# Rebalancing of the attention and layer-norm side work across engines, spread-out weight-mean steps, and a different queue for the FFN hidden-state stores

A Trainium2 kernel in raw Bass for eight cores, reviewed for correctness before it was run.

## The reference

~~~python
import numpy as np
import jax
import jax.numpy as jnp
def _softmax(x, axis=-1):
    return jax.nn.softmax(x, axis=axis)
def _gelu(x):
    return jax.nn.gelu(x, approximate=True)
def _silu(x):
    return jax.nn.silu(x)
def _sigmoid(x):
    return jax.nn.sigmoid(x)
def _layernorm(x, axis=-1, eps=1e-5):
    m = jnp.mean(x, axis=axis, keepdims=True)
    v = jnp.var(x, axis=axis, keepdims=True)
    return (x - m) / jnp.sqrt(v + eps)
def _scatter_add(tgt, idx, src, axis=0):
    return tgt.at[idx].add(src)
def _segment_sum(src, seg, n):
    return jax.ops.segment_sum(src, seg, n)
kernel_name = 'mk_seq_preln_d1_jaxref_2048_b43df5'
def setup_inputs(seed: int = 0):
    np.random.seed(seed)
    _w = jnp.asarray
    def _L0_attn_setup():
        import jax, jax.numpy as jnp
        import numpy as np
        D_MODEL = 2048
        NUM_HEADS = 16
        D_HEAD = D_MODEL // NUM_HEADS
        ROPE_THETA = 10000.0
        MAX_SEQ_LEN = 2048
        NEG_INF = -1e+30
        def _rope_tables(seq_len):
            pos = jnp.arange(seq_len, dtype=jnp.float32)[:, None]
            i = jnp.arange(0, D_HEAD, 2, dtype=jnp.float32)
            freqs = 1.0 / ROPE_THETA ** (i / D_HEAD)
            angles = pos * freqs
            return (jnp.cos(angles), jnp.sin(angles))
        def _apply_rope(x, cos, sin):
            x1 = x[..., 0::2]
            x2 = x[..., 1::2]
            r1 = x1 * cos - x2 * sin
            r2 = x1 * sin + x2 * cos
            return jnp.stack([r1, r2], axis=-1).reshape(x.shape)
        key = jax.random.key(seed)
        ks = jax.random.split(key, 5)
        b, s = (2, 2048)
        scale = 1.0 / np.sqrt(D_MODEL)
        return {'x': jax.random.normal(ks[0], (b, s, D_MODEL), jnp.float32), 'Wq': jax.random.normal(ks[1], (D_MODEL, D_MODEL), jnp.float32) * scale, 'bq': jnp.zeros((D_MODEL,), jnp.float32), 'Wk': jax.random.normal(ks[2], (D_MODEL, D_MODEL), jnp.float32) * scale, 'bk': jnp.zeros((D_MODEL,), jnp.float32), 'Wv': jax.random.normal(ks[3], (D_MODEL, D_MODEL), jnp.float32) * scale, 'bv': jnp.zeros((D_MODEL,), jnp.float32), 'Wo': jax.random.normal(ks[4], (D_MODEL, D_MODEL), jnp.float32) * scale, 'bo': jnp.zeros((D_MODEL,), jnp.float32)}
    _L0_attn_in = _L0_attn_setup()
    def _L0_ffn_setup():
        import jax, jax.numpy as jnp
        import numpy as np
        EPS = 1e-05
        def _weight_quant(w):
            scale = jnp.clip(jnp.mean(jnp.abs(w)), EPS, None)
            wq = jnp.clip(jnp.round(w / scale), -1.0, 1.0) * scale
            return w + jax.lax.stop_gradient(wq - w)
        def _act_quant(x):
            scale = 127.0 / jnp.clip(jnp.max(jnp.abs(x), axis=-1, keepdims=True), EPS, None)
            xq = jnp.clip(jnp.round(x * scale), -128.0, 127.0) / scale
            return x + jax.lax.stop_gradient(xq - x)
        def _bitlinear(x, w):
            return jnp.einsum('...i,oi->...o', _act_quant(x), _weight_quant(w))
        key = jax.random.key(seed)
        k1, k2, k3, k4 = jax.random.split(key, 4)
        d_model, d_ffn = (2048, 8192)
        B, S = (4, 2048)
        x = jax.random.normal(k1, (B, S, d_model), dtype=jnp.float32)
        w_gate = jax.random.normal(k2, (d_ffn, d_model), dtype=jnp.float32) * d_model ** (-0.5)
        w_up = jax.random.normal(k3, (d_ffn, d_model), dtype=jnp.float32) * d_model ** (-0.5)
        w_down = jax.random.normal(k4, (d_model, d_ffn), dtype=jnp.float32) * d_ffn ** (-0.5)
        return {'x': x, 'w_gate': w_gate, 'w_up': w_up, 'w_down': w_down}
    _L0_ffn_in = _L0_ffn_setup()
    _d = {
        "L0_attn_x": _L0_attn_in["x"],
        "L0_attn_Wq": _L0_attn_in["Wq"],
        "L0_attn_bq": _L0_attn_in["bq"],
        "L0_attn_Wk": _L0_attn_in["Wk"],
        "L0_attn_bk": _L0_attn_in["bk"],
        "L0_attn_Wv": _L0_attn_in["Wv"],
        "L0_attn_bv": _L0_attn_in["bv"],
        "L0_attn_Wo": _L0_attn_in["Wo"],
        "L0_attn_bo": _L0_attn_in["bo"],
        "L0_ffn_w_gate": _L0_ffn_in["w_gate"],
        "L0_ffn_w_up": _L0_ffn_in["w_up"],
        "L0_ffn_w_down": _L0_ffn_in["w_down"],
    }
    _x0 = _d["L0_attn_x"]
    _d["L0_attn_x"] = jax.random.normal(jax.random.fold_in(jax.random.key(seed), 1), (4, 4096, 2048), dtype=_x0.dtype)
    del _x0
    return _d
def reference(L0_attn_x, L0_attn_Wq, L0_attn_bq, L0_attn_Wk, L0_attn_bk, L0_attn_Wv, L0_attn_bv, L0_attn_Wo, L0_attn_bo, L0_ffn_w_gate, L0_ffn_w_up, L0_ffn_w_down):
    def _L0_attn_ref(x, Wq, bq, Wk, bk, Wv, bv, Wo, bo):
        import jax, jax.numpy as jnp
        import numpy as np
        D_MODEL = 2048
        NUM_HEADS = 16
        D_HEAD = D_MODEL // NUM_HEADS
        ROPE_THETA = 10000.0
        MAX_SEQ_LEN = 2048
        NEG_INF = -1e+30
        def _rope_tables(seq_len):
            pos = jnp.arange(seq_len, dtype=jnp.float32)[:, None]
            i = jnp.arange(0, D_HEAD, 2, dtype=jnp.float32)
            freqs = 1.0 / ROPE_THETA ** (i / D_HEAD)
            angles = pos * freqs
            return (jnp.cos(angles), jnp.sin(angles))
        def _apply_rope(x, cos, sin):
            x1 = x[..., 0::2]
            x2 = x[..., 1::2]
            r1 = x1 * cos - x2 * sin
            r2 = x1 * sin + x2 * cos
            return jnp.stack([r1, r2], axis=-1).reshape(x.shape)
        b, s, _ = x.shape
        q = x @ Wq.T + bq
        k = x @ Wk.T + bk
        v = x @ Wv.T + bv
        def split(t):
            return t.reshape(b, s, NUM_HEADS, D_HEAD).transpose(0, 2, 1, 3)
        q, k, v = (split(q), split(k), split(v))
        cos, sin = _rope_tables(s)
        q = _apply_rope(q, cos, sin)
        k = _apply_rope(k, cos, sin)
        scores = jnp.einsum('bhqd,bhkd->bhqk', q, k) / jnp.sqrt(jnp.float32(D_HEAD))
        causal = jnp.tril(jnp.ones((s, s), dtype=bool))
        scores = jnp.where(causal[None, None], scores, NEG_INF)
        attn = jax.nn.softmax(scores, axis=-1)
        out = jnp.einsum('bhqk,bhkd->bhqd', attn, v)
        out = out.transpose(0, 2, 1, 3).reshape(b, s, D_MODEL)
        return out @ Wo.T + bo
    def _L0_ffn_ref(x, w_gate, w_up, w_down):
        import jax, jax.numpy as jnp
        import numpy as np
        EPS = 1e-05
        def _weight_quant(w):
            scale = jnp.clip(jnp.mean(jnp.abs(w)), EPS, None)
            wq = jnp.clip(jnp.round(w / scale), -1.0, 1.0) * scale
            return w + jax.lax.stop_gradient(wq - w)
        def _act_quant(x):
            scale = 127.0 / jnp.clip(jnp.max(jnp.abs(x), axis=-1, keepdims=True), EPS, None)
            xq = jnp.clip(jnp.round(x * scale), -128.0, 127.0) / scale
            return x + jax.lax.stop_gradient(xq - x)
        def _bitlinear(x, w):
            return jnp.einsum('...i,oi->...o', _act_quant(x), _weight_quant(w))
        gate = _bitlinear(x, w_gate)
        up = _bitlinear(x, w_up)
        return _bitlinear(jax.nn.silu(gate) * up, w_down)
    x = L0_attn_x
    x = x + _L0_attn_ref(_layernorm(x, axis=-1), L0_attn_Wq, L0_attn_bq, L0_attn_Wk, L0_attn_bk, L0_attn_Wv, L0_attn_bv, L0_attn_Wo, L0_attn_bo)
    x = x + _L0_ffn_ref(_layernorm(x, axis=-1), L0_ffn_w_gate, L0_ffn_w_up, L0_ffn_w_down)
    return x
~~~

## The kernel before

This version passed the check below.

Parts that the change does not touch are left out, as marked.

~~~python
import numpy as np
from contextlib import ExitStack
import concourse.bass as bass
import concourse.mybir as mybir
from concourse.bass_utils import run_bass_kernel_spmd
F32 = mybir.dt.float32
BF16 = mybir.dt.bfloat16
FP8 = mybir.dt.float8e4
I32 = mybir.dt.int32
AF = mybir.ActivationFunctionType
ALU = mybir.AluOpType
AX = mybir.AxisListType
D = 2048
S = 4096
NH = 16
DH = 128
DF = 8192
OWN = 2048
NIC = D // 128
NW_OWN = OWN // 512
NW_KV = S // 512
NKB = S // 128
TWO_PI = 2.0 * np.pi
CH = float(np.round(TWO_PI * 2 ** 11) * 2.0 ** -11)
CM = float(np.round((TWO_PI - CH) * 2 ** 25) * 2.0 ** -25)
CL = float(np.round((TWO_PI - CH - CM) * 2 ** 39) * 2.0 ** -39)
CR = float(np.float32(TWO_PI - CH - CM - CL))
IH = float(np.float32(1.0 / TWO_PI))
IL = float(np.float32(1.0 / TWO_PI - IH))
PH = float(np.float32(np.pi / 2))
PM2 = float(np.float32(np.pi / 2 - PH))
PL2 = float(np.float32(np.pi / 2 - PH - PM2))
PIM = float(np.nextafter(np.float32(np.pi), np.float32(0.0)))
MAGIC = float(3 * 2 ** 51)
RND = float(3 * 2 ** 22)
SCALE = float(np.float32(1.0 / np.sqrt(128.0)))
# ... lines 37 to 43 left out
class Rec:
    FUSE = ("tensor_tensor", "tensor_scalar", "scalar_tensor_tensor", "tensor_copy",
# ... lines 46 to 86 left out
def build_program(upto=99):
    nc = bass.Bass("TRN2", target_bir_lowering=False)
    d_xkv = nc.dram_tensor("xkv", [S, D], F32, kind="ExternalInput")
    d_WqT = nc.dram_tensor("WqT", [D, D], F32, kind="ExternalInput")
    d_WkT = nc.dram_tensor("WkT", [D, D], F32, kind="ExternalInput")
    d_WvT = nc.dram_tensor("WvT", [D, D], F32, kind="ExternalInput")
    d_WoT = nc.dram_tensor("WoT", [D, D], F32, kind="ExternalInput")
    d_bqT = nc.dram_tensor("bqT", [128, NH], F32, kind="ExternalInput")
    d_bkT = nc.dram_tensor("bkT", [128, NH], F32, kind="ExternalInput")
    d_bqS = nc.dram_tensor("bqS", [128, NH], F32, kind="ExternalInput")
    d_bkS = nc.dram_tensor("bkS", [128, NH], F32, kind="ExternalInput")
    d_bvb = nc.dram_tensor("bvb", [128, D], F32, kind="ExternalInput")
    d_bob = nc.dram_tensor("bob", [128, D], F32, kind="ExternalInput")
    d_wgT = nc.dram_tensor("wgT", [D, DF], F32, kind="ExternalInput")
    d_wuT = nc.dram_tensor("wuT", [D, DF], F32, kind="ExternalInput")
    d_wdT = nc.dram_tensor("wdT", [DF, D], F32, kind="ExternalInput")
    d_qpos = nc.dram_tensor("qpos", [1, OWN], F32, kind="ExternalInput")
    d_pos = nc.dram_tensor("pos", [1, NKB + 128], F32, kind="ExternalInput")
    d_kpos = nc.dram_tensor("kpos", [128, NKB], F32, kind="ExternalInput")
    d_jcol = nc.dram_tensor("jcol", [128, 1], F32, kind="ExternalInput")
    d_sgn = nc.dram_tensor("sgn", [128, 1], F32, kind="ExternalInput")
    d_ident = nc.dram_tensor("ident", [128, 128], F32, kind="ExternalInput")
    d_out = nc.dram_tensor("out", [OWN, D], F32, kind="ExternalOutput")
    d_xlnkv = nc.dram_tensor("xlnkv", [S, D], BF16)
    d_qT = nc.dram_tensor("qTd", [D, OWN], BF16)
    d_kT = nc.dram_tensor("kTd", [D, S], BF16)
    d_v = nc.dram_tensor("vd", [NH, 128, NKB, 128], BF16)
    d_x1 = nc.dram_tensor("x1d", [OWN, D], F32)
    d_xint = nc.dram_tensor("xintd", [OWN, D], BF16)
    d_h = nc.dram_tensor("hd", [NW_OWN, DF // 512, 128, 2048], F32)
    d_w0 = nc.dram_tensor("w0d", [16, 128, 1024], FP8)
    d_wdt = nc.dram_tensor("wdtd", [4, 8, 128, 4096], FP8)
    Y = Rec("sync")
    T = Rec("tensor")
    V = Rec("vector")
    Sc = Rec("scalar")
    G = Rec("gpsimd")
    RECS = [Y, T, V, Sc, G]
    st = ExitStack()
    sems = []
    def mksem(name):
        s = Sem(st.enter_context(nc.semaphore(name)), name)
        sems.append(s)
        return s
    sT = mksem("sT")
    sV = mksem("sV")
    sS = mksem("sS")
    sG = mksem("sG")
    dm = {n: mksem("d_" + n) for n in
          ["misc", "x0", "x1", "xt0", "xt1", "w0", "st0", "st1", "q0", "q1",
           "kv0", "kv1", "c0", "c1", "h0", "h1", "o0", "o1", "p0", "p1",
           "g0", "g1", "u0", "u1", "dd0", "dd1", "wr0", "wr1", "wr2", "tn0",
           "tn1", "wa0", "wa1", "wb0", "wb1", "gx0", "gx1", "gs0", "gs1", "gi",
           "W0", "W1", "W2", "xl0", "xl1", "xl2", "ls0", "ls1", "bv", "bv1", "bv2", "kv2", "kv3", "tw", "ts", "wg0", "wg1", "wg2", "wg3", "l0", "l1", "l2", "wd0", "wd1", "wd2", "wd3",
           "xi0", "xi1", "xi2", "xi3", "ob0", "ob1", "ob2", "ob3", "vs0", "vs1", "vs2", "vs3",
           "r0", "r1", "r2"] + [f"t{w}" for w in range(8)]}
    def wait(rec, *toks):
        for sem, val in toks:
            if val > rec.seen.get(sem.name, 0):
                rec.seen[sem.name] = val
                rec.wait_ge(sem.h, val)
    def barrier_all():
        for r in RECS:
            wait(r, *[(s, s.v) for s in sems])
    sb = lambda name, shape, dt: st.enter_context(nc.sbuf_tensor(name, shape, dt))
    g_ones_row = sb("g_ones_row", [1, 128], F32)
    g_ones_col = sb("g_ones_col", [128, 1], F32)
    g_ident = sb("g_ident", [128, 128], BF16)
    g_sxinv = sb("g_sxinv", [128, NW_OWN * 4], F32)
    g_rec127 = sb("g_rec127", [128, 1], F32)
    g_hamax = sb("g_hamax", [128, NW_OWN * 4], F32)
    wstats = {}
    for mi in range(3):
        wstats[mi] = (sb(f"p4a_swn{mi}", [128, 1], F32),
                      sb(f"p4a_tau{mi}", [128, 1], F32),
                      sb(f"p4a_ntau{mi}", [128, 1], F32))
    pA = st.enter_context(ExitStack())
    sbA = lambda name, shape, dt: pA.enter_context(nc.sbuf_tensor(name, shape, dt))
    g_mask2 = sbA("g_mask2", [128, 256], BF16)
    g_onesb = sbA("g_onesb", [128, 128], BF16)
    g_negB = sbA("g_negB", [128, NH], F32)
    g_wtot = sbA("g_wtot", [128, 8], F32)
    att = sbA("att", [128, 32768], BF16)
    p01 = st.enter_context(ExitStack())
    sb01 = lambda name, shape, dt: p01.enter_context(nc.sbuf_tensor(name, shape, dt))
# ... lines 172 to 183 left out
    big = [st.enter_context(nc.psum_tensor(f"big{i}", [128, 1024], F32)) for i in range(2)]
    pb = [big[i // 2][:, (i % 2) * 512:(i % 2 + 1) * 512] for i in range(4)]
    pb += [st.enter_context(nc.psum_tensor(f"pb{i}", [128, 512], F32))[:] for i in (4, 5)]
    prel = [(sT, 0)] * 8
    def vop(meth, *a, **k):
        wait(V, (sV, sV.v))
        return sV.inc(getattr(V, meth)(*a, **k))
    def sop(meth, *a, **k):
        wait(Sc, (sS, sS.v))
        return sS.inc(getattr(Sc, meth)(*a, **k))
    def gop(meth, *a, **k):
        wait(G, (sG, sG.v))
        return sG.inc(getattr(G, meth)(*a, **k))
    def top(meth, *a, **k):
        return sT.inc(getattr(T, meth)(*a, **k))
    gop("memset", g_ones_row[:], 1.0)
    gop("memset", g_ones_col[:], 1.0)
    gop("memset", g_onesb[:], 1.0)
    gop("memset", g_sel[:], 0.0)
    gop("memset", g_sel[:, 15:16], 1.0)
    gop("memset", g_Bd[:], 0.0)
    gop("memset", g_c10k[:], 10000.0)
    gop("memset", g_c127[:], 127.0)
    gop("memset", g_sxinv[:], 0.0)
    memtok = (sG, sG.v)
    def mean_of(mi, col, bank, free, tot):
        b_swn, b_tau, b_ntau = wstats[mi]
        wait(T, (sV, sV.v), free)
        top("matmul", bank[0:1, 0:1], col, g_ones_col[:], start=True, stop=True)
        wait(V, (sT, sT.v))
        vop("tensor_scalar", tot, bank[0:1, 0:1], 1.0 / (D * DF), 1e-5, ALU.mult, ALU.max)
        wait(T, (sV, sV.v))
        top("matmul", bank[:, 0:1], g_ones_row[:], tot, start=True, stop=True)
        wait(V, (sT, sT.v))
        vop("tensor_scalar", b_swn[:], bank[:, 0:1], -1.0, None, ALU.mult)
        vop("tensor_scalar", b_tau[:], bank[:, 0:1], 0.5, None, ALU.mult)
        vop("tensor_scalar", b_ntau[:], bank[:, 0:1], -0.5, None, ALU.mult)
    kvR = att[:, 0:18432]
    qTb = [att[:, 18432 + i * 512:18944 + i * 512] for i in range(3)]
    Eb = [att[:, 19968 + i * 1024:20992 + i * 1024] for i in range(4)]
    ctxT0 = att[:, 24064:32256]
    hsem = [dm["kv0"], dm["kv1"], dm["xt0"], dm["kv2"], dm["kv3"]]
    heads = [(t, h) for t in range(NW_OWN) for h in range(NH)]
    htok = {}
    hdone = {}
    LAST3 = 3 * NH - 1
    def kv_of(n):
        if n <= LAST3:
            b = (n % 3) * 6144
# ... lines 233 to 235 left out
    def load_head(n):
# ... lines 237 to 240 left out
        if n > LAST3 + 2:
            wait(Y, hdone[n - 2])
        elif n > LAST3:
            wait(Y, hdone[n - 2], hdone[n - 3])
        elif n >= 3:
            wait(Y, hdone[n - 3])
        if n >= 3:
            wait(Y, hdone[n - 3])
        W = 1024 * (t + 1)
        hsem[sl].inc(Y.dma_start(qTb[n % 3][:], d_qT.ap()[h * 128:(h + 1) * 128,
                                                        t * 512:(t + 1) * 512]), 16)
        hsem[sl].inc(Y.dma_start(kt[:, :W], d_kT.ap()[h * 128:(h + 1) * 128, :W]), 16)
        hsem[sl].inc(Y.dma_start(
            vt[:, :W], d_v.ap()[h].rearrange("p k d -> p (k d)")[:, :W]), 16)
        htok[n] = (hsem[sl], hsem[sl].v)
    with ExitStack() as p1:
        sb1 = lambda name, shape, dt: p1.enter_context(nc.sbuf_tensor(name, shape, dt))
        banks = pb + [p1.enter_context(nc.psum_tensor(f"p1b{i}", [128, 512], F32))[:]
# ... lines 259 to 276 left out
        NEARLY = 28
# ... lines 278 to 302 left out
        KQ = [(k, g) for k in ("k", "q") for g in range(8)]
        WV = [W0f, W1f, W2f, W1f]
        WSRC = {"v": d_WvT, "k": d_WkT, "q": d_WqT}
# ... lines 306 to 467 left out
        def wa_reduce():
# ... lines 469 to 473 left out
            if sl == 0:
                wait(V, tok, *([wcoltok[0]] if j == 0 and k else []))
                sV.inc(V.tensor_reduce(wcol[:, j // 2:j // 2 + 1], wat[sl], AX.X, ALU.add,
                                       apply_absolute_value=True))
                wfree[sl] = (sV, sV.v)
            else:
                wait(Sc, tok, *([wcoltok[0]] if j == 1 and k > 1 else []))
                sS.inc(Sc.activation(wat[sl], wat[sl], AF.Abs,
                                     accum_out=wcol[:, 32 + j // 2:33 + j // 2]))
# ... lines 483 to 501 left out
        NT = NKB + 128
        def tables():
# ... lines 504 to 511 left out
            nbank[0] += 1
            wait(T, tok, bankfree[bk], postok)
            top("matmul", banks[bk][:, 0:1], g_ones_row[:], tsm[0:1, 1:2], start=True, stop=True)
            top("matmul", banks[bk][:, 128:128 + NT], g_ones_row[:], posr, start=True,
# ... lines 516 to 660 left out
        for gi, u in enumerate(KQ):
# ... lines 662 to 672 left out
            for hh in range(2):
                h = g * 2 + hh
                for w in range(nw):
# ... lines 676 to 686 left out
                    e = i % 2
                    wait(Sc, mtok, qsfree[e])
                    sS.inc(Sc.activation(qs[e][0:64, :], banks[bk][64:128, :], AF.Identity))
                    sS.inc(Sc.activation(qs[e][64:128, :], banks[bk][0:64, :], AF.Identity))
# ... lines 691 to 731 left out
    NTB = OWN // 128
    with ExitStack() as p2:
        p2l = ExitStack()
        p2r = ExitStack()
        sb2 = lambda name, shape, dt: p2l.enter_context(nc.sbuf_tensor(name, shape, dt))
        sb3 = lambda name, shape, dt: p2r.enter_context(
            nc.sbuf_tensor(name, shape, dt, side="right"))
        sbk = lambda name, shape, dt: p2.enter_context(
            nc.sbuf_tensor(name, shape, dt, side="right"))
        pb67 = [st.enter_context(nc.psum_tensor(f"p2b{i}", [128, 512], F32)) for i in (6, 7)]
# ... lines 742 to 749 left out
        g_bob = sb3("p2_bob", [128, D], F32)
        xres = [sb3(f"p2_xr{i}", [128, D], F32) for i in range(2)]
        Wosb = sb3("p2_Wo", [128, NIC * D], BF16)
        ctxT1 = sb3("p2_ctxT1", [128, NH * 512], BF16)
        ctxT = [ctxT0, ctxT1]
        NEB = 4
        LAG = 3
# ... lines 757 to 762 left out
        def wo_load(parts):
            for _ in range(parts):
                if wopart[0] < 16:
                    part = wopart[0]
                    wopart[0] += 1
                    wsem.inc(G.dma_start(Wosb[:, part * D:(part + 1) * D],
                                         d_WoT.ap()[part * 128:(part + 1) * 128, :]), 16)
        dm["misc"].inc(Y.dma_start(g_bob[:], d_bob.ap()), 16)
        bobtok = (dm["misc"], dm["misc"].v)
        def pairs_of(t):
            diag = [(8 * t + j, 8 * t + 4 + j, j * 128) for j in range(4)]
# ... lines 774 to 777 left out
        sumfree = [(sS, 0)]
        ctxfree = [(sV, 0), (sV, 0)]
        ctxTfree = [None, None]
        ctxdone = {}
        wofree = {}
        xsem = [dm["gx0"], dm["gx1"]]
        x1sem = [dm["gs0"], dm["gs1"]]
        xisem = dm["gi"]
        xrfree = [(sV, 0), (sV, 0)]
        x1free = [[], []]
        xifree = []
        xistored = {}
        xrtok = {}
        vq = []
        def xr_load(tb):
            if tb >= NTB:
                return
            sl = tb % 2
            r = ((tb // 4) * 8 + tb % 4) * 128
            wait(G, xrfree[sl])
            xsem[sl].inc(G.dma_start(xres[sl][:], d_xkv.ap()[r:r + 128, :]), 16)
            tok = (xsem[sl], xsem[sl].v)
            def add_bo():
                wait(V, tok, bobtok)
                xrtok[tb] = (sV, vop("tensor_tensor", xres[sl][:], xres[sl][:], g_bob[:],
                                     ALU.add))
            return add_bo
        def ln2(tb):
            sl = tb % 2
            x1 = x1b[sl]
            mx, mn, a, b, s6, s7 = [c[:] for c in cw]
            mean = bag[sl][:, 0:1]
            var = bag[sl][:, 1:2]
            def store_x1():
                wait(G, (sV, sV.v))
                x1sem[sl].inc(G.dma_start(d_x1.ap()[tb * 128:(tb + 1) * 128, :], x1[:]), 16)
            def stats(i):
                def f():
                    if i == 0:
                        store_x1()
                    vop("bn_stats", bst[:, i * 6:(i + 1) * 6], x1[:, i * 512:(i + 1) * 512])
                return f
            def aggr():
                vop("bn_aggr", bag[sl][:], bst[:])
                vop("tensor_scalar", rs[sl][:], var, 1e-5, None, ALU.add)
                wait(Sc, (sV, sV.v))
                sop("activation", rs[sl][:], rs[sl][:], AF.Ln)
                sop("activation", rs[sl][:], rs[sl][:], AF.Exp, bias=0.0, scale=-0.5)
            def fmax():
                vop("tensor_reduce", mx, x1[:], AX.X, ALU.max)
            def fmin():
                vop("tensor_reduce", mn, x1[:], AX.X, ALU.min)
            def cols():
                vop("tensor_tensor", a, mx, mean, ALU.subtract)
                vop("tensor_tensor", b, mean, mn, ALU.subtract)
                vop("tensor_tensor", a, a, b, ALU.max)
                wait(V, (sS, sS.v))
                vop("tensor_tensor", a, a, rs[sl][:], ALU.mult)
                vop("tensor_scalar", a, a, 1e-5, None, ALU.max)
                vop("tensor_scalar", g_sxinv[:, tb:tb + 1], a, g_rec127[:], None, ALU.mult)
                vop("reciprocal", b, g_sxinv[:, tb:tb + 1])
                vop("tensor_tensor", s6, rs[sl][:], b, ALU.mult)
                vop("tensor_tensor", s7, mean, s6, ALU.mult)
                vop("tensor_scalar", s7, s7, -1.0, None, ALU.mult)
            def scale():
                wait(V, (x1sem[sl], x1sem[sl].v))
                vop("tensor_scalar", x1[:], x1[:], s6, s7, ALU.mult, ALU.add)
            def rnd():
                wait(V, *xifree)
                vop("tensor_scalar", xib[:], x1[:], RND, -RND, ALU.add, ALU.add)
                x1free[sl] = [(sV, sV.v)]
                wait(G, (sV, sV.v))
                xisem.inc(G.dma_start(d_xint.ap()[tb * 128:(tb + 1) * 128, :], xib[:]), 16)
                xifree[:] = [(xisem, xisem.v)]
                xistored[tb] = (xisem, xisem.v)
            return [stats(0), stats(1), stats(2), stats(3), aggr, fmax, fmin, cols, scale, rnd]
        def wo_group(w, g, bank):
            tbl, dmc = g // 4, g % 4
            tb = w * 4 + tbl
            def mm(c):
                def f():
                    if c == NH - 1:
                        wait(T, ctxdone[(w, NH - 1)])
                    if c == 0:
                        wait(T, (wsem, wsem.v), ctxdone[(w, NH - 2)])
                        if bank in wofree:
                            wait(T, wofree[bank])
                    m = T.matmul(WOB[bank],
                                 ctxT[w % 2][:, c * 512 + tbl * 128:c * 512 + (tbl + 1) * 128],
                                 Wosb[:, c * D + dmc * 512:c * D + (dmc + 1) * 512],
                                 start=(c == 0), stop=(c == NH - 1))
                    if c == NH - 1:
                        sT.inc(m)
                        if g == 15:
                            ctxTfree[w % 2] = (sT, sT.v)
                        evac()
                return f
            def evac():
                if tb not in xrtok:
                    pend.pop(tb)()
                wait(V, (sT, sT.v), xrtok[tb], *(x1free[tb % 2] if dmc == 0 else []))
                vop("tensor_tensor", x1b[tb % 2][:, dmc * 512:(dmc + 1) * 512], WOB[bank],
                    xres[tb % 2][:, dmc * 512:(dmc + 1) * 512], ALU.add)
                wofree[bank] = (sV, sV.v)
                if dmc == 3:
                    xrfree[tb % 2] = (sV, sV.v)
                    vq.extend(ln2(tb))
                    nxt = xr_load(tb + 2)
                    if nxt:
                        pend[tb + 2] = nxt
            return [mm(c) for c in range(NH)]
        WOB = {0: psum_o[:], 1: pb[0], 2: pb[1], 3: pb[2], 4: pb[3]}
        pend = {0: xr_load(0), 1: xr_load(1)}
        fillq = []
        ngrp = [0]
        def groups_at(t, h):
            if t == 1:
                return 0 if h < 4 else 1 + (h % 3 == 0)
            return 0 if h == 0 else 1 + (h == NH - 1)
        steps = []
        for n, (t, h) in enumerate(heads):
            pl = pairs_of(t)
            for i, pr in enumerate(pl):
                steps.append((n, t, h, i, len(pl), pr))
        done = []
        epi = []
        def consume(g):
            n, t, h, i, np_, (ka, kb, c0) = steps[g]
# ... lines 906 to 911 left out
            for half, kk in enumerate((ka, kb)):
                lo = c0 or 0
                T.matmul(cx[:, lo:512], vt[:, kk * 128:(kk + 1) * 128],
                         Eb[e][:, half * 512 + lo:(half + 1) * 512],
                         start=(i == 0 and half == 0), stop=(i == np_ - 1 and half == 1))
            if i == 0:
                wait(T, sumfree[0])
            for half in range(2):
                lo = c0 or 0
                m = T.matmul(psum_s[:, lo:512], g_onesb[:],
                             Eb[e][:, half * 512 + lo:(half + 1) * 512],
                             start=(i == 0 and half == 0), stop=(i == np_ - 1 and half == 1))
            sT.inc(m)
            Efree[e] = (sT, sT.v)
            if i == np_ - 1:
                hdone[n] = (sT, sT.v)
                epi.append((n, t, h, (sT, sT.v)))
        def epilogue():
            n, t, h, tok = epi.pop(0)
            r = rinv
            wait(Sc, tok)
            wait(Sc, ctxfree[(n + 1) % 2])
            sop("activation", r[:], psum_s[:], AF.Identity)
# ... lines 935 to 951 left out
        def tern0(j, step):
# ... lines 953 to 961 left out
            elif step == 1:
                wait(V, (dm["tw"], dm["tw"].v))
                vop("tensor_scalar", twp[:], twf[:], tau[:], None, ALU.is_gt)
            else:
# ... lines 966 to 973 left out
        for g in range(len(steps) + LAG):
            if g < len(steps):
# ... lines 976 to 983 left out
                if i == 0:
                    fillrate = -(-4 * len(fillq) // (3 * np_))
                bank = big[g % 2]
                wait(T, scfree[g % 2])
                if i == 0:
                    wait(T, htok[n])
                lo = c0 or 0
                for half, kk in enumerate((ka, kb)):
                    m = T.matmul(bank[:, half * 512 + lo:(half + 1) * 512],
                                 kt[:, kk * 128:(kk + 1) * 128],
                                 qTb[n % 3][:, lo:512], start=True, stop=True)
                sT.inc(m)
                e = g % NEB
                wait(Sc, (sT, sT.v))
                if Efree[e]:
                    wait(Sc, Efree[e])
                src = bank[:].rearrange("p (b q) -> p b q", b=2)[:, :, lo:512]
                dst = Eb[e][:].rearrange("p (b q) -> p b q", b=2)[:, :, lo:512]
                sop("activation", dst, src, AF.Exp, bias=g_negB[:, h:h + 1], scale=SCALE)
                scfree[g % 2] = (sS, sS.v)
                etok = (sS, sS.v)
                if c0 is not None:
                    md = Eb[e][:].rearrange("p (b q) -> p b q", b=2)[:, :, c0:c0 + 128]
                    wait(V, etok)
                    vop("tensor_tensor", md, md, g_mask2[:].rearrange("p (b q) -> p b q", b=2),
                        ALU.mult)
                    etok = (sV, sV.v)
                done.append(etok)
                for _ in range(fillrate):
                    if fillq:
                        fillq.pop(0)()
            if g >= LAG:
                consume(g - LAG)
            if epi:
                epilogue()
            if g < 96 and g % 6 == 5:
                wait(G, (sS, sS.v))
                wo_load(1)
            if g in (8, 16):
                mi = g // 8 - 1
                vop("tensor_tensor", g_wtot[:, 2 * mi:2 * mi + 1], g_wtot[:, 2 * mi:2 * mi + 1],
                    g_wtot[:, 2 * mi + 1:2 * mi + 2], ALU.add)
                mean_of(mi, g_wtot[:, 2 * mi:2 * mi + 1], psum_o, (sV, sV.v),
                        g_wtot[0:1, 4 + mi:5 + mi])
                wofree[0] = (sV, sV.v)
            if vq and (g >= len(steps) or steps[g][5][2] is None):
                vq.pop(0)()
        wofree.update({b: scfree[0] for b in (1, 2)})
        wofree.update({b: scfree[1] for b in (3, 4)})
        attn = [(s, s.v) for s in (sT, sS, sV)] + [tstok[0]]
        p2l.close()
        pA.close()
        NFW = DF // 512
        NTOK = OWN // 128
        pbx = pb + [p[:] for p in pb67]
        p4 = st.enter_context(ExitStack())
        sb4 = lambda name, shape, dt: p4.enter_context(nc.sbuf_tensor(name, shape, dt))
# ... lines 1041 to 1047 left out
        sbf = lambda name, shape, dt: p4f.enter_context(nc.sbuf_tensor(name, shape, dt))
        wg0 = sbf("p4_wg0", [128, 2 * NIC * 512], FP8)
        wgt, wut = [wg0[:, 0:8192]], [wg0[:, 8192:16384]]
        xiT = [sbf(f"p4_xiT{w}", [128, NIC * 512], BF16) for w in range(2)]
        Cg = sbf("p4_Cg", [128, OWN], F32)
# ... lines 1053 to 1058 left out
        w0tok = (dm["dd1"], dm["dd1"].v)
        gop("memset", ones128[:], 1.0)
        gop("memset", hacc[:], 0.0)
        hacctok = (sG, sG.v)
        vop("tensor_copy", identf[:], g_ident[:])
        xts = [dm["xt1"], dm["h0"], dm["x0"], dm["x1"]]
        xtok = {}
        def xi_load(w):
# ... lines 1067 to 1072 left out
            xtok[w] = (xts[w], xts[w].v)
        def row_prep(col):
            for b in range(4):
                vop("tensor_scalar", diag[b][:], identf[:], col[:, b:b + 1], None, ALU.mult)
            return (sV, sV.v)
        def row_mm(bank, *free):
            wait(T, hacctok, *free)
            for b in range(4):
                m = T.matmul(pbx[bank][:, b * 128:(b + 1) * 128], ones128[:], diag[b][:],
                             start=True, stop=True)
            sT.inc(m)
        def gate_row(w, bank):
            wait(V, (sT, sT.v))
            vop("tensor_copy", Cg[:, w * 512:(w + 1) * 512], pbx[bank][:])
# ... lines 1087 to 1109 left out
        sbr = lambda name, shape, dt: p2r.enter_context(
            nc.sbuf_tensor(name, shape, dt, side="right"))
        if True:
# ... lines 1113 to 1138 left out
            def tern_a(k, ltok, tau):
                wait(V, ltok, (sV, sV.v))
                vop("tensor_scalar", wpb[:], wfb[k % 3][:], tau[:], None, ALU.is_gt)
            def tern_b(k, out, ntau, free):
                if free:
                    wait(V, free)
                vop("scalar_tensor_tensor", out, wfb[k % 3][:], ntau[:], wpb[:],
                    ALU.is_lt, ALU.subtract, saturate=False)
                wlfree[k % 3] = (sV, sV.v)
            def stripe_jobs(fw):
                slf = fw % 2
                jobs = []
# ... lines 1151 to 1158 left out
                return jobs
            def down_jobs(fw):
                jobs = []
                for ti in range((fw - 7) * 8, (fw - 6) * 8) if 7 <= fw < 15 else ():
# ... lines 1163 to 1183 left out
            def mean_sum():
                if wmq:
                    k, tok = wmq.pop(0)
                    wait(Sc, tok)
                    sS.inc(Sc.activation(wmb[k % 2][:], wmb[k % 2][:], AF.Abs,
                                         accum_out=wmcol[:, k:k + 1]))
                    wmfree[k % 2] = (sS, sS.v)
                    mean_load()
            def mean_down(bank, free):
                wait(V, wmfree[0], wmfree[1])
                vop("tensor_reduce", wmean[:, 0:1], wmcol[:], AX.X, ALU.add)
                wait(T, (sV, sV.v), free)
                top("matmul", pbx[bank][:, 0:1], ones128[:], wmean[:, 0:1], start=True,
                    stop=True)
                wait(V, (sT, sT.v))
                vop("tensor_scalar", wmean[:, 1:2], pbx[bank][:, 0:1], 1.0 / (D * DF), 1e-5,
                    ALU.mult, ALU.max)
                vop("tensor_scalar", swn_d[:], wmean[:, 1:2], -1.0, None, ALU.mult)
                vop("tensor_scalar", tau_d[:], wmean[:, 1:2], 0.5, None, ALU.mult)
# ... lines 1203 to 1205 left out
            def feed_load():
                if queue:
                    k = job[0]
                    job[0] += 1
                    j = queue.pop(0)
                    loaded.append((k, j, w_load(j[0], k)))
            stripefree = [None, None]
            def tern_first():
                k, (src, out, tau, ntau, ti), ltok = loaded[0]
                tern_a(k, ltok, tau)
            def tern_second(fw):
                k, (src, out, tau, ntau, ti), ltok = loaded.pop(0)
                free = wdfree[ti % 2] if ti is not None else stripefree[fw % 2]
                tern_b(k, out, ntau, free)
                vt = (sV, sV.v)
                feed_load()
                if ti is not None:
                    wait(Y, vt)
                    for dmc in range(4):
                        wsem[ti % 2].inc(Y.dma_start(
                            d_wdt.ap()[dmc, ti // 8, :, (ti % 8) * 512:(ti % 8 + 1) * 512],
                            wdb[ti % 2][:, dmc * 512:(dmc + 1) * 512]), 16)
                    wdfree[ti % 2] = (wsem[ti % 2], wsem[ti % 2].v)
                return vt
            bankfree = {0: wofree[1], 1: wofree[2], 2: wofree[3], 3: wofree[4],
                        4: rowfree[0], 5: rowfree[1], 6: sumfree[0], 7: wofree[0]}
            sttok = {}
            sttok[0] = w0tok
            last15 = []
            w3 = 0
            mean_load()
            mean_load()
            tgfree = [None, None]
            hsem = [dm["g0"], dm["h1"], dm["dd0"]]
            hfree = [[], [], []]
            abfree = [None, None]
            late = []
            accfree = [hacctok] * NW_OWN
            n = [0]
            def row_max():
                e, w, tok = late.pop(0)
                ha = hacc[:, w * 512:(w + 1) * 512]
                wait(V, tok, accfree[w])
                sV.inc(V.tensor_tensor(ha, ha, abb[e][:], ALU.max))
                abfree[e] = accfree[w] = (sV, sV.v)
            hqt = [x[:] for x in xiT] + [wm[:].bitcast(BF16), wg1[:].bitcast(BF16)]
            Fb = Cg
            lsem = [dm["l0"], dm["l1"], dm["l2"]]
            lfree = [None] * 3
            htoks = {}
            qtok = {}
            downdone = {}
            QG = [(w, g) for w in range(NW_OWN) for g in range(16)]
# ... lines 1259 to 1262 left out
            def q_load():
                k = len(ql)
                if k < len(QG):
# ... lines 1266 to 1268 left out
                    wait(G, *htoks[QG[k]])
                    lsem[sl].inc(G.dma_start(wfb[sl][:], d_h.ap()[QG[k][0], QG[k][1]]), 16)
                    ql.append((lsem[sl], lsem[sl].v))
            def q_do(*frees):
                k = nq[0]
# ... lines 1274 to 1282 left out
                lfree[sl] = qtok[(w, g)] = (sV, sV.v)
            def h_max(w, bank, free):
                c = slice(w * 4, w * 4 + 4)
                wait(T, accfree[w], free)
                for b in range(4):
                    tr = T.transpose(pbx[bank][:, b * 128:(b + 1) * 128],
# ... lines 1289 to 1302 left out
                return row_prep(hf[:, c]), btok
            def h_row(w, bank, dtok, free):
                row_mm(bank, dtok, free)
                wait(V, (sT, sT.v))
# ... lines 1307 to 1322 left out
            for fw in range(NFW):
# ... lines 1324 to 1332 left out
                if True:
                    for u, (fs, w) in enumerate(units):
# ... lines 1335 to 1366 left out
                        bg, bu = i % 4, 4 + i % 4
                        wait(T, xtok[w], sttok[fw], bankfree[bg])
                        for ic in range(NIC):
                            mm = T.matmul(pbx[bg][:],
                                          wgt[slf][:, ic * 512 + fs * 128:
                                                   ic * 512 + (fs + 1) * 128],
                                          xiT[w][:, ic * 512:(ic + 1) * 512],
                                          start=(ic == 0), stop=(ic == NIC - 1))
                        gtok = (sT, sT.inc(mm))
                        wait(T, bankfree[bu])
                        for ic in range(NIC):
                            mm = T.matmul(pbx[bu][:],
                                          wut[slf][:, ic * 512 + fs * 128:
                                                   ic * 512 + (fs + 1) * 128],
                                          xiT[w][:, ic * 512:(ic + 1) * 512],
                                          start=(ic == 0), stop=(ic == NIC - 1))
# ... lines 1383 to 1391 left out
                        sS.inc(Sc.activation(sgb[e][:], tgb[e][:], AF.Silu))
                        tgfree[e] = stok = (sS, sS.v)
                        if late:
                            row_max()
                        if loaded and (fw > 0 or i >= 4):
                            tern_first()
                        h = hb[i % 3]
                        wait(V, stok, utok)
                        wait(V, *hfree[i % 3])
                        sV.inc(V.tensor_tensor(h[:], pbx[bu][:], sgb[e][:], ALU.mult))
                        bankfree[bu] = htok = (sV, sV.v)
                        hs = hsem[i % 3]
                        wait(Y, htok)
                        hs.inc(Y.dma_start(d_h.ap()[w, fw, :, fs * 512:(fs + 1) * 512],
                                           h[:]), 16)
                        wait(Sc, htok, *(abfree[e:e + 1] if i > 1 else []))
                        sS.inc(Sc.activation(abb[e][:], h[:], AF.Abs))
                        htoks.setdefault((w, fw), []).append((hs, hs.v))
                        hfree[i % 3] = [(hs, hs.v), (sS, sS.v)]
                        if fw == NFW - 1 and u >= 8:
                            q_do(last15[(u - 8) // 4])
                            q_load()
                        if fw == NFW - 1 and u % 4 == 3:
                            last15.append(utok)
                        late.append((e, w, (sS, sS.v)))
                        if i >= 12 and i % 3 != 2:
                            mean_sum()
                        if loaded and (fw > 0 or i >= 4):
                            isdown = loaded[0][1][4] is not None
                            vt = tern_second(fw + 1)
                            if not isdown:
                                sttok[fw + 1] = vt
                stripefree[slf] = (sT, sT.v)
            while late:
                row_max()
            x1in = [x1b[0][:, i * 512:(i + 1) * 512] for i in range(4)]
# ... lines 1428 to 1432 left out
            bfree = bankfree
            wait(Sc, *x1free[0], *x1free[1], *[(s, s.v) for s in x1sem])
            for g in range(8, 16):
                q_do(last15[g // 4])
# ... lines 1437 to 1522 left out
def host_inputs(inputs):
# ... lines 1524 to 1551 left out
    jcol = np.tile(np.arange(64, dtype=np.float32), 2).reshape(128, 1)
# ... lines 1553 to 1579 left out
~~~

## The change

The change takes side work off the Vector and Sync streams. The residual-bias add moves to GpSimd, and for the last four token blocks the scaling of the second layer norm moves to ScalarE. The gate and up weight means become three short hops each, between steps 66 and 80, so that TensorE and VectorE no longer stop for one serial chain. The FFN hidden-state stores go out on the GpSimd queue with three semaphores of their own, and a completion list makes reuse of the two `x1b` buffers explicit.

~~~diff
--- before.py
+++ after.py
@@ -136,9 +136,9 @@
           ["misc", "x0", "x1", "xt0", "xt1", "w0", "st0", "st1", "q0", "q1",
            "kv0", "kv1", "c0", "c1", "h0", "h1", "o0", "o1", "p0", "p1",
            "g0", "g1", "u0", "u1", "dd0", "dd1", "wr0", "wr1", "wr2", "tn0",
            "tn1", "wa0", "wa1", "wb0", "wb1", "gx0", "gx1", "gs0", "gs1", "gi",
-           "W0", "W1", "W2", "xl0", "xl1", "xl2", "ls0", "ls1", "bv", "bv1", "bv2", "kv2", "kv3", "tw", "ts", "wg0", "wg1", "wg2", "wg3", "l0", "l1", "l2", "wd0", "wd1", "wd2", "wd3",
+           "W0", "W1", "W2", "xl0", "xl1", "xl2", "ls0", "ls1", "bv", "bv1", "bv2", "kv2", "kv3", "tw", "ts", "wg0", "wg1", "wg2", "wg3", "l0", "l1", "l2", "hs0", "hs1", "hs2", "wd0", "wd1", "wd2", "wd3",
            "xi0", "xi1", "xi2", "xi3", "ob0", "ob1", "ob2", "ob3", "vs0", "vs1", "vs2", "vs3",
            "r0", "r1", "r2"] + [f"t{w}" for w in range(8)]}
     def wait(rec, *toks):
         for sem, val in toks:
@@ -205,20 +205,8 @@
     gop("memset", g_c10k[:], 10000.0)
     gop("memset", g_c127[:], 127.0)
     gop("memset", g_sxinv[:], 0.0)
     memtok = (sG, sG.v)
-    def mean_of(mi, col, bank, free, tot):
-        b_swn, b_tau, b_ntau = wstats[mi]
-        wait(T, (sV, sV.v), free)
-        top("matmul", bank[0:1, 0:1], col, g_ones_col[:], start=True, stop=True)
-        wait(V, (sT, sT.v))
-        vop("tensor_scalar", tot, bank[0:1, 0:1], 1.0 / (D * DF), 1e-5, ALU.mult, ALU.max)
-        wait(T, (sV, sV.v))
-        top("matmul", bank[:, 0:1], g_ones_row[:], tot, start=True, stop=True)
-        wait(V, (sT, sT.v))
-        vop("tensor_scalar", b_swn[:], bank[:, 0:1], -1.0, None, ALU.mult)
-        vop("tensor_scalar", b_tau[:], bank[:, 0:1], 0.5, None, ALU.mult)
-        vop("tensor_scalar", b_ntau[:], bank[:, 0:1], -0.5, None, ALU.mult)
     kvR = att[:, 0:18432]
     qTb = [att[:, 18432 + i * 512:18944 + i * 512] for i in range(3)]
     Eb = [att[:, 19968 + i * 1024:20992 + i * 1024] for i in range(4)]
     ctxT0 = att[:, 24064:32256]
@@ -786,8 +774,9 @@
         xrfree = [(sV, 0), (sV, 0)]
         x1free = [[], []]
         xifree = []
         xistored = {}
+        lndone = []
         xrtok = {}
         vq = []
         def xr_load(tb):
             if tb >= NTB:
@@ -797,11 +786,12 @@
             wait(G, xrfree[sl])
             xsem[sl].inc(G.dma_start(xres[sl][:], d_xkv.ap()[r:r + 128, :]), 16)
             tok = (xsem[sl], xsem[sl].v)
             def add_bo():
-                wait(V, tok, bobtok)
-                xrtok[tb] = (sV, vop("tensor_tensor", xres[sl][:], xres[sl][:], g_bob[:],
-                                     ALU.add))
+                if tb not in xrtok:
+                    wait(G, tok, bobtok)
+                    xrtok[tb] = (sG, gop("tensor_tensor", xres[sl][:], xres[sl][:], g_bob[:],
+                                         ALU.add))
             return add_bo
         def ln2(tb):
             sl = tb % 2
             x1 = x1b[sl]
@@ -839,19 +829,24 @@
                 vop("tensor_tensor", s6, rs[sl][:], b, ALU.mult)
                 vop("tensor_tensor", s7, mean, s6, ALU.mult)
                 vop("tensor_scalar", s7, s7, -1.0, None, ALU.mult)
             def scale():
-                wait(V, (x1sem[sl], x1sem[sl].v))
-                vop("tensor_scalar", x1[:], x1[:], s6, s7, ALU.mult, ALU.add)
+                if tb < 12:
+                    wait(V, (x1sem[sl], x1sem[sl].v))
+                    vop("tensor_scalar", x1[:], x1[:], s6, s7, ALU.mult, ALU.add)
+                else:
+                    wait(Sc, (x1sem[sl], x1sem[sl].v), (sV, sV.v))
+                    sop("activation", x1[:], x1[:], AF.Identity, bias=s7, scale=s6)
             def rnd():
-                wait(V, *xifree)
+                wait(V, *xifree, *([(sS, sS.v)] if tb >= 12 else []))
                 vop("tensor_scalar", xib[:], x1[:], RND, -RND, ALU.add, ALU.add)
                 x1free[sl] = [(sV, sV.v)]
                 wait(G, (sV, sV.v))
                 xisem.inc(G.dma_start(d_xint.ap()[tb * 128:(tb + 1) * 128, :], xib[:]), 16)
                 xifree[:] = [(xisem, xisem.v)]
                 xistored[tb] = (xisem, xisem.v)
-            return [stats(0), stats(1), stats(2), stats(3), aggr, fmax, fmin, cols, scale, rnd]
+            return [stats(0), stats(1), stats(2), stats(3), aggr, fmax, fmin, cols, scale, rnd,
+                    lambda: lndone.append(tb)]
         def wo_group(w, g, bank):
             tbl, dmc = g // 4, g % 4
             tb = w * 4 + tbl
             def mm(c):
@@ -872,8 +867,10 @@
                             ctxTfree[w % 2] = (sT, sT.v)
                         evac()
                 return f
             def evac():
+                while dmc == 0 and tb >= 2 and tb - 2 not in lndone:
+                    vq.pop(0)()
                 if tb not in xrtok:
                     pend.pop(tb)()
                 wait(V, (sT, sT.v), xrtok[tb], *(x1free[tb % 2] if dmc == 0 else []))
                 vop("tensor_tensor", x1b[tb % 2][:, dmc * 512:(dmc + 1) * 512], WOB[bank],
@@ -884,13 +881,15 @@
                     vq.extend(ln2(tb))
                     nxt = xr_load(tb + 2)
                     if nxt:
                         pend[tb + 2] = nxt
+                        vq.append(nxt)
             return [mm(c) for c in range(NH)]
         WOB = {0: psum_o[:], 1: pb[0], 2: pb[1], 3: pb[2], 4: pb[3]}
         pend = {0: xr_load(0), 1: xr_load(1)}
         fillq = []
         ngrp = [0]
+        MEAN0 = 66
         def groups_at(t, h):
             if t == 1:
                 return 0 if h < 4 else 1 + (h % 3 == 0)
             return 0 if h == 0 else 1 + (h == NH - 1)
@@ -1018,15 +1017,29 @@
                 epilogue()
             if g < 96 and g % 6 == 5:
                 wait(G, (sS, sS.v))
                 wo_load(1)
-            if g in (8, 16):
-                mi = g // 8 - 1
-                vop("tensor_tensor", g_wtot[:, 2 * mi:2 * mi + 1], g_wtot[:, 2 * mi:2 * mi + 1],
-                    g_wtot[:, 2 * mi + 1:2 * mi + 2], ALU.add)
-                mean_of(mi, g_wtot[:, 2 * mi:2 * mi + 1], psum_o, (sV, sV.v),
-                        g_wtot[0:1, 4 + mi:5 + mi])
-                wofree[0] = (sV, sV.v)
+            if MEAN0 <= g < MEAN0 + 16:
+                mi, hop = (g - MEAN0) // 8, (g - MEAN0) % 8
+                col = g_wtot[:, 2 * mi:2 * mi + 1]
+                tot = g_wtot[0:1, 4 + mi:5 + mi]
+                if hop == 0:
+                    vop("tensor_tensor", col, col, g_wtot[:, 2 * mi + 1:2 * mi + 2], ALU.add)
+                    mtok = (sV, sV.v)
+                elif hop == 3:
+                    wait(T, mtok)
+                    top("matmul", psum_o[0:1, 0:1], col, g_ones_col[:], start=True, stop=True)
+                    wait(V, (sT, sT.v))
+                    vop("tensor_scalar", tot, psum_o[0:1, 0:1], 1.0 / (D * DF), 1e-5, ALU.mult,
+                        ALU.max)
+                    mtok = (sV, sV.v)
+                elif hop == 6:
+                    wait(T, mtok)
+                    top("matmul", psum_o[:, 0:1], g_ones_row[:], tot, start=True, stop=True)
+                    wait(V, (sT, sT.v))
+                    for t_s, f in zip(wstats[mi], (-1.0, 0.5, -0.5)):
+                        vop("tensor_scalar", t_s[:], psum_o[:, 0:1], f, None, ALU.mult)
+                    wofree[0] = (sV, sV.v)
             if vq and (g >= len(steps) or steps[g][5][2] is None):
                 vq.pop(0)()
         wofree.update({b: scfree[0] for b in (1, 2)})
         wofree.update({b: scfree[1] for b in (3, 4)})
@@ -1235,9 +1248,9 @@
             w3 = 0
             mean_load()
             mean_load()
             tgfree = [None, None]
-            hsem = [dm["g0"], dm["h1"], dm["dd0"]]
+            hsem = [dm["hs0"], dm["hs1"], dm["hs2"]]
             hfree = [[], [], []]
             abfree = [None, None]
             late = []
             accfree = [hacctok] * NW_OWN
@@ -1400,10 +1413,10 @@
                         wait(V, *hfree[i % 3])
                         sV.inc(V.tensor_tensor(h[:], pbx[bu][:], sgb[e][:], ALU.mult))
                         bankfree[bu] = htok = (sV, sV.v)
                         hs = hsem[i % 3]
-                        wait(Y, htok)
-                        hs.inc(Y.dma_start(d_h.ap()[w, fw, :, fs * 512:(fs + 1) * 512],
+                        wait(G, htok)
+                        hs.inc(G.dma_start(d_h.ap()[w, fw, :, fs * 512:(fs + 1) * 512],
                                            h[:]), 16)
                         wait(Sc, htok, *(abfree[e:e + 1] if i > 1 else []))
                         sS.inc(Sc.activation(abb[e][:], h[:], AF.Abs))
                         htoks.setdefault((w, fw), []).append((hs, hs.v))
~~~

## The check

The check is the build for the chip, then a run in the instruction-level simulator with its race detector on. The run must end, and the outputs must be finite and agree with the reference within bounds. The ways it can end:

A. it passes
B. a data race: two accesses to the same memory (SBUF, PSUM or DRAM) that nothing orders, a PSUM bank conflict among them
C. a semaphore race: a wait that different increments can meet, or an increment or clear that is not ordered with a wait and can change what the wait sees
D. deadlock or hang: instructions wait on each other for ever, whether the build finds the cycle, the simulator stops, or the run times out
E. NaN or inf turns up in an output or on the way
F. wrong values: finite, but they differ from the reference by more than the check allows
G. a read of memory that was never written or still holds another tile's data, or an access out of bounds
H. the build refuses the kernel: no space, an operand or instruction that the hardware rules do not allow, or a check of the builder such as low-precision accumulation
I. the chip stops the program with an error

## The review, before the run

Every token is a pair of semaphore and current count, taken after the increment was recorded. A wait can therefore only name earlier recorded work, and moving work between streams cannot by itself close a cycle.

**Weight means.**
- Hops fall at g = 66, 69, 72 for `mi` 0 and 74, 77, 80 for `mi` 1.
- `psum_o` is also Wo bank 0. Tile t=0 has 64 steps and t=1 has 8 per head. `groups_at` returns 0 for t=1, h<4, so the first Wo matmul is recorded no earlier than g=96. It waits on `wofree[0]`, set at g=80.
- Hop 3 waits on `mtok` from the add. VectorE waits on `sT` before reading, and hop 6 waits on the write of `tot`. The hop 3 of `mi` 1 waits on a later `sV`, which covers the three reads of hop 6.
- The factors (-1, 0.5, -0.5) match the order swn, tau, ntau in `wstats`.
- The doubtful point is the reader `tern0`, which compares against `tau[:]`. The values used to exist after g=8 and g=16 and now exist after g=72 and g=80. The call site of `tern0` is not shown. A call in the first head of t=1 would read unwritten SBUF. Its 16 parts match 16 heads, and a later query tile is the likelier place.
- `mean_of` is deleted. Its only visible call went with it, and `mean_down` has its own chain.

**Bias add on GpSimd.**
- `add_bo` waits on the load and on `bobtok`, and `gop` orders it behind GpSimd's earlier compute work. Evacuation waits on `xrtok[tb]`, now an `sG` token.
- The next load into the same `xres` slot waits on `xrfree`, a VectorE token recorded after that wait, so GpSimd's access is covered transitively. The same chain covers later reuse of `g_bob`.
- The closure now sits in both `pend` and `vq`. The guard `if tb not in xrtok` makes the second call harmless.

**`x1b` reuse.**
- A block now adds 11 or 12 entries to `vq`, where it added 10. In t=1 there are about four non-diagonal pops per head, so the queue could lag.
- The `while ... tb - 2 not in lndone` loop runs the old block to its end before `x1free` is read. It cannot pop an empty list, because `ln2(tb-2)` was queued at that block's `dmc == 3`.
- The tail that drains `vq` is hidden. The old code also left entries after the main loop: the last w=2 group evacuates near i=10 of 16, leaving at most nine pops for ten entries. The tail therefore already had to drain leftovers.

**ScalarE scale for tb >= 12.**
- It waits on the `x1` store and on `(sV, sV.v)`, which covers `s6`, `s7` and all statistics reads. `rnd` then waits on `sS` before VectorE reads `x1`.
- The shared `cw` columns `s6` and `s7` are rewritten only by a later `cols`, after that wait.
- The Trainium skill page "ScalarE: Activation LUTs" gives func(scale*in+bias) as a single-rounding multiply-add with per-partition operands. Only a value almost exactly on a rounding boundary could move by one quantum.

**Hidden-state stores.**
- GpSimd waits on `htok`, and VectorE rewrites `hb[i % 3]` only after `hfree`, so each `hs` semaphore has one store in flight.
- 256 units over three semaphores give at most 86 × 16 = 1376.
- `q_load` waits on all four tokens of a slab before reading `d_h`, so sharing the GpSimd queue is not relied on for order.
- Loss of the Sync wait matters only if hidden code used it implicitly. The visible Sync work has its own wait, such as `wait(Y, vt)`.
- `h` goes unchanged to an F32 tensor that a Sync DMA filled before, so no new cast arises.

**Resources.** The four engine semaphores and 92 named ones make 96, under the 256 on the core that the skill's overview gives, of which some are reserved. No SBUF or PSUM allocation is added. `barrier_all` walks `sems`, which includes the new three.

The place that deserves the least trust is the distance between the later `wstats` writes and the first `tern0` compare. Next is the hidden tail's handling of a longer `vq`.

Chances: A 0.81, B 0.05, C 0.01, D 0.02, E 0.02, F 0.03, G 0.03, H 0.02, I 0.01.

Forecast: A

## The result

The version passed the check. It also gave the right result on a Trainium2 chip.

## Which parts matter

Each of these was run through the same check:

- the change without its part at lines 843 to 853 (from `wait(V, (x1sem[sl], x1sem[sl].v))`) of the kernel before: was refused by the build ("IndexError: pop from empty list /   line 1521, in build: nc, st, RECS = build_program(upto) /   line 1008, in build_program: fillq.pop(0)()")

## Why

**The `x1b` drain.** This is the one place where a run with a part left out speaks.
- `evac()` now begins with `while dmc == 0 and tb >= 2 and tb - 2 not in lndone:` and `vq.pop(0)()`. It ends because `ln2(tb-2)` was queued when that block reached `dmc == 3`, and the list it queues ends in `lambda: lndone.append(tb)`.
- The run without the part from line 843 lacked that marker, along with the ScalarE scale and the wait in `rnd`. The build stopped with "IndexError: pop from empty list" under `fillq.pop(0)()`.
- `fillq` is tested before its pop, and `pend` is a dict. Of the code shown, the empty list can only be `vq`. The condition is first live at `w = 0`, `g = 8`, where `tb = 2` and `dmc = 0`. With `lndone` empty for ever, the loop pops until nothing is left. The printed traceback ends above that frame, so this step is read from the code.
- The loop has a purpose. In t=1 a block spans about three heads, with about four pops each, so about 12 pops meet up to 12 entries. If the queue lagged without the loop, `evac` would see an old `x1free` and write `x1b` before the old block's later steps were even recorded. That slip is not run.

**Weight means in `psum_o`.** Hops fall at g = 66, 69, 72 and 74, 77, 80. Groups of t=1 begin at h = 4, that is g = 64 + 4·8 = 96 or later. They wait on `wofree[0]`, set by the last hop. A `MEAN0` large enough to pass g = 96 could place `start=True` matmuls inside an open Wo accumulation in the same bank (not run).

**Bias add on GpSimd.** `wait(G, tok, bobtok)` puts it after both loads, and `xrtok[tb]` puts the evacuation after it. `xrfree`, a VectorE token taken after that evacuation, guards the next load. The later `attn` list omits `sG`, and adds for the last blocks may not yet have a VectorE evacuation behind them there. The add touches only `xres` and `g_bob`, which are allocated in `p2r`, and the code shown closes only `p2l` and `pA` at that point. The closure is in both `pend` and `vq`; `if tb not in xrtok` stops a second add for the same block.

**ScalarE scale for `tb >= 12`.** `(sV, sV.v)` orders the writes of `s6` and `s7` and the earlier reads of `x1` before it. In `rnd`, `[(sS, sS.v)] if tb >= 12` makes VectorE wait before it reads `x1`. Without that wait, nothing shown orders the two engines on `x1` (not run).

**Hidden-state stores.** `wait(G, htok)` precedes each store. `wait(V, *hfree[i % 3])` keeps one store per slot and per semaphore in flight, so the count is unambiguous. `q_load` waits on `htoks` before it reads `d_h`, so the shared GpSimd queue is not relied on for order.

**What is not settled.** The left-out run removed three things together and failed at build, so it says nothing about the ScalarE scale or its waits. No other part was tested alone. The call site of `tern0` is not shown; the pass shows only that its thresholds gave acceptable results where they are. The reference inputs have `bo` all zeros, so output values cannot show a missing or repeated bias add; the race check speaks to its ordering, and only the code to whether it happens exactly once.

## On a chip

The version also gave the right result on a Trainium2 chip, so the usual gap is closed for that run. One run does not cover every timing: the skill's DMA page says DMAs on one queue are not ordered in completion, and here the completion waits in the code, such as `*hfree[i % 3]` and `*htoks[QG[k]]`, carry that order.

## The review in hindsight

The forecast of A was right. The deciding step was following each moved operation to the token its consumer waits on: `xrtok` for the bias add, `sS` in `rnd`, `hfree` and `htoks` for the stores. The mean hops were placed before g = 96 with numbers.

On the drain loop the review wrote: "It cannot pop an empty list, because `ln2(tb-2)` was queued at that block's `dmc == 3`." The conclusion holds, and the review counted the marker among its "11 or 12 entries", but this sentence states only half of the reason. Queuing the block is not enough; its list must also end in the marker `lambda: lndone.append(tb)`. The left-out run had the block queued and still emptied the list.

The review found the repeated bias add harmless by its guard, which is correct. It did not note that `bo` is zero in the setup, so the values alone could not have confirmed it. The place it trusted least, the first `tern0` compare, did no harm in the run.

## What to carry to other kernels

When a build-time loop drains a work queue until a marker appears, check that every job list it may run really appends that marker; the version without it was refused with an empty-list pop. When an operation moves to another engine, follow both its new input waits and the token its reader takes, and check that later reuse is still reached through that chain. Look at the test inputs too: an added term whose operand is all zeros can be missing or repeated without the output values showing it.
